# A change to a kernel

A Trainium2 kernel in raw Bass. Each change is traced through the code before it is run; then its result is given, and at the end why.

## The inputs

From the reference program:

~~~python
kernel_name = 'mk_xattn_ffn_d2_seqx_r4_a936d3'
~~~

The reference program's inputs, by name, type and shape:

~~~text
x: float32 [8, 256, 512]
ctx_2048: float32 [8, 256, 512]
mask_Bx1x2048_fk1: float32 [8, 1, 512]
mask_BxSx4224_bf0: bool [8, 256, 1056]
L0_xattn_Wq: float32 [256, 256]
L0_xattn_bq: float32 [256]
L0_xattn_Wk: float32 [256, 256]
L0_xattn_bk: float32 [256]
L0_xattn_Wv: float32 [256, 256]
L0_xattn_bv: float32 [256]
L0_ffn_weight1: bfloat16 [1408, 512]
L0_ffn_weight2: bfloat16 [1408, 512]
L0_ffn_weight3: bfloat16 [512, 1408]
L1_xattn_wq: float32 [512, 512]
L1_xattn_wk: float32 [512, 512]
L1_xattn_wv: float32 [512, 512]
L1_xattn_wo: float32 [512, 512]
L1_ffn_w1: float32 [1408, 512]
L1_ffn_w2: float32 [1408, 512]
L1_ffn_w3: float32 [512, 1408]
~~~

## The kernel

This version passes the check below. Parts that the changes do not touch are left out, as marked.

~~~python
from contextlib import ExitStack
import concourse.bass as bass
from concourse import mybir
F32 = mybir.dt.float32
BF16 = mybir.dt.bfloat16
FP16 = mybir.dt.float16
ALU = mybir.AluOpType
ACT = mybir.ActivationFunctionType
AX = mybir.AxisListType
P = 128
B = 8
S = 256
D = 512
F = 1408
DK = D // P
SK = S // P
FK = F // P
HEADS = 16
HD = S // HEADS
# ... lines 20 to 22 left out
NEG = 1.0e6
Q_PART = [0, 0, 0, 1, 1, 2]
K_PART = [0, 1, 2, 0, 1, 0]
MASK_ROW = len(Q_PART) * HD
MASK_ROWS = 9
MAX_ROW = MASK_ROW + MASK_ROWS
STACK = MAX_ROW + 3
LEVEL = [-1.0, -0.6953125, -0.5234375, -0.39453125, -0.28515625, -0.1845703125, -0.09130859375, 0.0,
         0.07958984375, 0.1611328125, 0.24609375, 0.337890625, 0.44140625, 0.5625, 0.72265625, 1.0]
FROM = [None, -0.84375, -0.60546875, -0.45703125, -0.337890625, -0.234375, -0.1376953125, -0.04541015625,
        0.0400390625, 0.12060546875, 0.2041015625, 0.29296875, 0.390625, 0.50390625, 0.64453125, 0.86328125]
QB = 64
BLOCKS = F * D // QB
BPP = BLOCKS // P
SP_P = 88
ROUND = 1.5 * 2.0 ** 23
XS = 1024.0
HS = 64.0
# ... lines 41 to 50 left out
class Chain:
    def __init__(self, eng, sem, base=0):
        self.eng, self.sem, self.base, self.n = eng, sem, base, 0
    def __call__(self, instruction):
        instruction.then_inc(self.sem, 1)
        self.n += 1
        self.eng.wait_ge(self.sem, self.base + self.n)
def make_tools(nc, ctx):
    def sb(name, shape, dt):
        return ctx.enter_context(nc.sbuf_tensor(name, shape, dt))
    def ps(name, shape, dt=F32):
        return ctx.enter_context(nc.psum_tensor(name, shape, dt))
    def sem(name):
        return ctx.enter_context(nc.semaphore(name))
    return sb, ps, sem
# ... lines 66 to 77 stand in the diff
        pk = sb("super_peak", [SP_P, 3, P], F32)
        ones = sb("ones", [P, P], F32)
        psum_ = sb("peak_sum", [SP_P, 3], F32)
        mean = sb("peak_mean", [SP_P, 3], BF16)
        cen = sb("centred", [SP_P, 3, P], BF16)
        top = sb("centred_peak", [SP_P, 6], F32)
        qf = sb("qf", [SP_P, 6], BF16)
        rq = sb("qf_inv", [SP_P, 6], F32)
# ... lines 86 to 297 stand in the diff
        wq = sb("wq", [P, SK, S], F32)
        wk = sb("wk", [P, SK, S], F32)
        wv = sb("wv", [P, SK, S], F32)
# ... lines 301 to 319 left out
        qf = [sb(f"qf{i}", [P, D], F32) for i in range(2)]
# ... lines 321 to 352 left out
        MISC = {
# ... lines 354 to 383 left out
        block = ctx.enter_context(nc.Block())
# ... lines 385 to 513 left out
                        x = nc.tensor.matmul(pM[0:3 * G, P * tt:P * (tt + 1)], nmp[:, :, :, tt], keep["identb"][:],
                                             start=True, stop=True)
# ... lines 516 to 779 left out
            nc.vector.tensor_scalar(bq4[:], bq[:], 0.25, None, ALU.mult).then_inc(s["bias"], 1)
# ... lines 781 to 812 left out
def dense_block(nc, keep, dram, A, out):
    with ExitStack() as ctx:
        sb, ps, sem = make_tools(nc, ctx)
# ... lines 816 to 824 left out
        xl = sb("xl", [P, DK, S], FP16)
        xt = sb("xt", [P, DK, S], F32)
# ... lines 827 to 839 stand in the diff
        v = [sb(f"v{h}", [P, SK, D], F32) for h in range(2)]
        cn = [sb(f"cn{h}", [P, SK, D], F32) for h in range(2)]
# ... lines 842 to 846 left out
        bias = sb("bias", [P, SK], F32)
        rsum = [sb(f"rsum{h}", [P, SK], F32) for h in range(2)]
        rinv = sb("rinv", [P, SK], F32)
        bank = [ps(f"double{i}", [P, 2, D]) for i in range(4)]
# ... lines 851 to 857 left out
        dve_did = sem("dve_did")
        ln_var = sem("ln_var2")
        ln_rstd = sem("ln_rstd2")
# ... lines 861 to 872 stand in the diff
        JOBS = (ups(0, 0) + [("turn", 0, 1, 0), ("down", 0, 0, 0)] + ups(0, 1)
                + [("turn", 1, 0, 0), ("down", 0, 1, 0), ("k", 1, 0, 0), ("q", 1, 0, 0), ("v", 1, 0, 0), ("turn", 1, 1, 0),
# ... lines 875 to 877 left out
                + ups(2, 0) + [("turn", 2, 1, 0), ("down", 2, 0, 0)] + ups(2, 1)
# ... lines 879 to 889 left out
        def at(n):
# ... lines 891 to 914 left out
        c_src = A["ctx"].rearrange("b (k p) d -> b p k d", p=P)
        ct_src = A["ctxt"].rearrange("b (k p) t -> b p k t", p=P)
# ... lines 917 to 923 stand in the diff
                sp.dma_start(wat[n][:], A[f"a1w{n}t"].rearrange("(k p) e -> p k e", p=P)).then_inc(w_in, 16)
            def contexts(it, h):
                sp.dma_start(cn[h][:], c_src[2 * it + h]).then_inc(c_in[h], 16)
                sp.dma_start(ct[h][:], ct_src[2 * it + h]).then_inc(c_in[h], 16)
            def body(it, last=False):
                for h in range(2):
                    wait(sp, made, made_at(it, find("av", 1, h)) - N)
                    contexts(it, h)
                for h in range(2):
                    sp.wait_ge(dve_did, dve_at(it, find("down", 2, h)) - (last and h == 1))
                    sp.dma_start(o_dst[2 * it + h], x[:, h]).then_inc(x_out[h], 16)
                    sp.wait_ge(x_out[h], 16 * (it + 1))
                    if not last:
                        sp.dma_start(x[:, h], x_src[2 * it + 2 + h]).then_inc(x_in[h], 16)
            body(0)
            with sp.Fori(1, B // 2 - 1) as it:
                body(it)
            body(B // 2 - 1, True)
        @block.tensor
        def _(pe):
            def turned_by(n):
                job = JOBS[n]
# ... lines 946 to 958 left out
            def turn(it, l, h, ps_, ln_no):
# ... lines 960 to 963 left out
                        y = nc.tensor.transpose(ps_[:, k // 2, c:c + P], xn[:, t, P * k:P * (k + 1)], keep["identf"][:])
                return y
            def product(it, job, ps_):
                kind, l, h, i = job
                if kind == "up":
                    if i == 0:
                        pe.wait_ge(dve_did, turn_count("dve", it, l, h))
                    w = keep["f0"] if l == 0 else keep["f1"]
                    f0, m = UPS[i]
                    for e in range(m):
                        for n in range(2):
                            for k in range(DK):
                                for part in (xh, xl):
                                    y = nc.tensor.matmul(ps_[:, e, S * n:S * (n + 1)], w[n][:, k, P * (f0 + e):P * (f0 + e + 1)],
                                                         part[:, k, :], start=(k == 0 and part is xh),
                                                         stop=(k == DK - 1 and part is xl))
# ... lines 980 to 986 stand in the diff
                        for r in range(parts):
                            for t in range(SK):
# ... lines 989 to 1025 left out
                if kind == "av":
                    pe.wait_ge(act_did, act_at(it, find("pt", 1, h)))
# ... lines 1028 to 1034 left out
                pe.wait_ge(act_did, act_at(it, find("av", 1, h)))
                for t in range(SK):
                    for k in range(DK):
# ... lines 1038 to 1052 stand in the diff
                        continue
                    free(it, n)
                    if job[0] == "turn":
# ... lines 1056 to 1065 left out
        def _(act):
            def part(it, n, job, count):
                kind, l, h, i = job
                src = bank[n % 4]
                act.wait_ge(made, count)
                flat = src[:].rearrange("p a b -> p (a b)")
# ... lines 1072 to 1102 left out
        def _(pool):
            nc.gpsimd.memset(halfpow[:], -0.5).then_inc(const, 1)
            pool.wait_ge(const, 1)
            def power(n):
                pool.wait_ge(ln_var, n + 1)
                wait(pool, ln_done, 2 * n)
                nc.gpsimd.tensor_tensor(rstd[:], mv[:, :, 1], halfpow[:], ALU.pow).then_inc(ln_rstd, 1)
            power(0)
            with pool.Fori(1, 3 * B) as n:
                power(n)
        @block.vector
        def _(dve):
            def norm(it, l, h, step):
# ... lines 1116 to 1133 left out
                for k in range(SK):
                    nc.vector.tensor_scalar(xn[:, k, :], x[:, h, k, :], mv[:, k, 0:1], rstd[:, k:k + 1],
                                            ALU.subtract, ALU.mult).then_inc(ln_done, 1)
            def part(it, n, job, count, acount, step):
                kind, l, h, i = job
                src = bank[n % 4]
                flat = src[:].rearrange("p a b -> p (a b)")
                if kind == "turn":
                    dve.wait_ge(act_did, acount)
                    nc.vector.scalar_tensor_tensor(xl[:].rearrange("p k t -> p (k t)"), flat, XS,
                                                   xh[:].rearrange("p k t -> p (k t)"), ALU.mult,
                                                   ALU.subtract).then_inc(dve_did, 1)
                elif kind == "up":
                    f0, m = UPS[i]
                    dve.wait_ge(act_did, acount)
                    a, b_ = src[:, 0:m, 0:S], src[:, 0:m, S:2 * S]
                    if i == 0:
                        o = find("down", l, 1 - h)
                        wait(dve, made, made_at(it, o) if h else made_at(it, o) - N)
# ... lines 1153 to 1162 stand in the diff
                        nc.vector.scalar_tensor_tensor(hid1[:, 1, f0:f0 + m, :], ga[:, 0:m], 0.5 * HS / XS,
                                                       hid1[:, 0, f0:f0 + m, :], ALU.mult,
# ... lines 1165 to 1171 stand in the diff
                elif kind == "s":
                    dve.wait_ge(made, count)
                    step(nc.vector.tensor_reduce(mx[:], src[:], AX.X, ALU.max, negate=True))
                    nc.vector.tensor_scalar(bias[:], mx[:], float(D) ** -0.5, None, ALU.mult).then_inc(dve_did, 1)
                else:
                    dve.wait_ge(made, count)
# ... lines 1178 to 1181 left out
                    y.then_inc(dve_did, 1)
                    dve.wait_ge(dve_did, dve_at(it, n))
# ... lines 1184 to 1208 stand in the diff
            lead = start.n
            def body(it, last=False, base=None):
                step = Chain(dve, chain, base)
                for n, job in enumerate(JOBS):
# ... lines 1213 to 1216 left out
                    kind, l, h, _ = job
                    if kind in ("down", "wo") and l < 2:
                        dve.wait_ge(dve_did, dve_at(it, n))
# ... lines 1220 to 1227 left out
def build(nc, A, out, stop_after=3):
    dram = {
        "peak": nc.dram_tensor("scr_peak", (3, BLOCKS), F32, kind="Internal").ap(),
        "rep": nc.dram_tensor("scr_rep", (3, BLOCKS), BF16, kind="Internal").ap(),
        "rowq": nc.dram_tensor("scr_rowq", (B, MASK_ROWS, D), BF16, kind="Internal").ap(),
        "rowk": nc.dram_tensor("scr_rowk", (B, MASK_ROWS + 3, D), BF16, kind="Internal").ap(),
        "q": nc.dram_tensor("scr_q", (B, 3, S, D), BF16, kind="Internal").ap(),
        "k": nc.dram_tensor("scr_k", (B, 3, S, D), BF16, kind="Internal").ap(),
        "x1": nc.dram_tensor("scr_x1", (B, S, D), F32, kind="Internal").ap(),
    }
    with ExitStack() as ctx:
        sb, ps, sem = make_tools(nc, ctx)
        keep = {
            "identf": sb("identf", [P, P], F32),
            "identb": sb("identb", [P, P], BF16),
            "f0": [sb("f0w1", [P, DK, F], BF16), sb("f0w2", [P, DK, F], BF16), sb("f0w3", [P, FK, D], BF16)],
            "f1": [sb("f1w1", [P, DK, F], BF16), sb("f1w2", [P, DK, F], BF16), sb("f1w3", [P, FK, D], BF16)],
        }
# ... lines 1246 to 1272 left out
    arrays, A = {}, {}
# ... lines 1274 to 1276 left out
        A[name] = nc.dram_tensor(f"in_{name}", a.shape, mybir.dt.from_np(a.dtype), kind="ExternalInput").ap()
# ... lines 1278 to 1281 left out
~~~

## The check

Each version is built for the chip and then run in the instruction-level simulator with its race detector on. The run must end, and the outputs must be finite and agree with the reference within bounds. A version can fail by a data race, a semaphore race, a deadlock, NaN or inf, wrong values, a read of memory that it has not written, or a refusal by the build. The simulator fills memory that was never written with NaN and refuses most reads of bytes that still belong to an earlier tile. The race detector takes semaphore waits and drains, with what follows from them, as order. Queue order serves between TensorE's matmuls and transposes, except in the row-tile case below; on another engine it does not order a compute instruction's write after an earlier compute instruction's read, whatever the distance. It also counts as data races, when nothing orders them, two engines on one PSUM bank and 32-partition quadrant, reads included; two matmuls from different row tiles of one tiling mode into one bank and quadrant; and two Pool instructions in which different Q7 cores both read or both write the same 16 partitions, the cores being counted from each operand's start partition. A wait on an engine's compute instruction covers its earlier compute instructions. Most reads of SBUF or PSUM bytes last written under another tensor's name are refused, padding included.

## Change 1, to the kernel above

~~~diff
--- before.py
+++ after.py
@@ -66,12 +66,25 @@
 def weights_block(nc, keep, dram, A):
     with ExitStack() as ctx:
         sb, ps, sem = make_tools(nc, ctx)
-        wn = [sb(f"w_natural{w}", [P, BPP * QB], BF16) for w in range(3)]
-        sc = sb("w_scaled", [P, BPP * QB], BF16)
-        up = sb("w_upper", [P, BPP * QB], BF16)
-        lo = sb("w_lower", [P, BPP * QB], BF16)
-        tm = sb("w_term", [P, BPP * QB], BF16)
-        wf = sb("w_float", [P, BPP * QB], F32)
+        WIDE = BPP * QB
+        UNIT = WIDE // 4
+        UB = BPP // 4
+        UNITS = 12
+        CHUNKS = ((0, 512), (512, 448), (960, 448))
+        ON_ACT = (2, 4, 7, 9, 12, 14)
+        ON_DVE = tuple(i for i in range(1, 16) if i not in ON_ACT)
+        NA, ND = len(ON_ACT), len(ON_DVE)
+        RING_A, RING_D = 6, 7
+        RISE = [None] + [LEVEL[i] - LEVEL[i - 1] for i in range(1, 16)]
+        OFFSET = LEVEL[0] + sum(RISE[i] for i in ON_ACT) / 2
+        MIX = [("d", 0), ("d", 1), ("a", 0), ("d", 2), ("a", 1), ("d", 3), ("d", 4), ("a", 2), ("d", 5), ("a", 3),
+               ("d", 6), ("a", 4), ("d", 7), ("d", 8), ("a", 5)]
+        wn = [sb(f"w_natural{w}", [P, WIDE], BF16) for w in range(3)]
+        wq = sb("w_quantised", [P, WIDE], BF16)
+        sd = sb("step_dve", [P, RING_D, UNIT], BF16)
+        sa = sb("step_act", [P, RING_A, UNIT], BF16)
+        diag = sb("level_diag", [P, 16, P], BF16)
+        edge = sb("level_edge", [P, NA], F32)
         peak = sb("block_peak", [P, 3, BPP], F32)
         rpeak = sb("block_peak_inv", [P, 3, BPP], F32)
         rep = sb("block_scale", [P, 3, BPP], BF16)
@@ -86,212 +99,358 @@
         qs = sb("q_scaler", [SP_P, 3, P], F32)
         dq = sb("dequantised", [SP_P, 3, P], BF16)
         rp = sb("rep_super", [SP_P, 3, P], BF16)
-        asum = sb("abs_sum", [P, 3], F32)
+        wf = sb("w_float", [P, 4, UNIT], F32)
+        asum = sb("abs_sum", [P, 3, 4], F32)
+        total = sb("abs_total", [P, 3], F32)
         thr = sb("threshold", [P, 3], F32)
         nthr = sb("neg_threshold", [P, 3], F32)
         mk = sb("mask_rows", [B, D], F32)
         mr = sb("mask_rest", [B, D], F32)
         rowq = sb("rows_q", [B, MASK_ROWS, D], BF16)
         rowk = sb("rows_k", [B, MASK_ROWS + 3, D], BF16)
+        acc = [ps(f"level{i}", [P, 3, 512]) for i in range(2)]
         pt = [ps(f"turned{i}", [P, 1024], BF16) for i in range(2)]
-        pm = ps("sums", [P, 512])
         w_in = [sem(f"w_in{w}") for w in range(3)]
-        wf_in = sem("wf_in")
         const_a = sem("const_a")
         const_b = sem("const_b")
+        edge_set = sem("edge_set")
+        diag_set = sem("diag_set")
         chain = sem("chain")
+        chain_p = sem("chain_pool")
         peak_done = sem("peak_done")
-        peak_out = sem("peak_out")
-        peak_in = sem("peak_in")
+        peak_out = [sem(f"peak_out{r}") for r in range(2)]
+        peak_in = [sem(f"peak_in{r}") for r in range(2)]
         sum_done = sem("sum_done")
+        wf_in = [sem(f"wf_in{c}") for c in range(4)]
+        abs_done = sem("abs_done")
+        gamma_pe = sem("gamma_pe")
+        gamma_read = sem("gamma_read")
+        tern = sem("tern")
         mean_pe = sem("mean_pe")
+        mean_read = sem("mean_read")
         rep_done = sem("rep_done")
-        rep_out = sem("rep_out")
-        rep_in = sem("rep_in")
-        scaled = sem("scaled")
-        wq_done = sem("wq_done")
+        rep_out = [sem(f"rep_out{r}") for r in range(2)]
+        rep_in = [sem(f"rep_in{r}") for r in range(2)]
+        clipped = sem("clipped")
+        d_made = sem("d_made")
+        a_made = sem("a_made")
+        d_used = sem("d_used")
+        a_used = sem("a_used")
+        unit_dve = sem("unit_dve")
         turned = sem("turned")
         turned_act = sem("turned_act")
-        turned_dve = sem("turned_dve")
-        abs_done = sem("abs_done")
-        gamma_pe = sem("gamma_pe")
-        tern = sem("tern")
         mask_in = sem("mask_in")
         mask_done = sem("mask_done")
         mask_out = sem("mask_out")
         nat = [A["f0w1"].rearrange("(i p) d -> p i d", p=P), A["f0w2"].rearrange("(i p) d -> p i d", p=P),
                A["f0w3"].rearrange("(i p) d -> p i d", p=P)]
-        tiles = [FK, FK, DK]
         width = [D, D, F]
+        GROUP = [(0, 1), (1, 3)]
         flt = [A["f1w1t"].rearrange("(k p) f -> p k f", p=P), A["f1w2t"].rearrange("(k p) f -> p k f", p=P),
                A["f1w3t"].rearrange("(k p) f -> p k f", p=P)]
+        f1 = [keep["f1"][t][:].rearrange("p k f -> p (k f)") for t in range(3)]
+        ABS_AFTER = {1: 0, 5: 1, 8: 2}
+        TERNARY_AFTER = {2: [(0, 0)], 3: [(0, 1), (0, 2)], 4: [(0, 3)], 6: [(1, 0), (1, 1)], 7: [(1, 2), (1, 3)],
+                         10: [(2, 0), (2, 1)], 11: [(2, 2), (2, 3)]}
+        def runs(c):
+            lo, hi = UNIT * c, UNIT * (c + 1)
+            return 1 + (lo % D > 0) + (hi % D > 0)
         def blocks_of(flat, w):
             return flat[w].rearrange("(i p j) -> p i j", p=P, j=width[w] // QB)
-        jobs = []
+        turns = []
         for w in range(3):
-            for k in range(width[w] // P):
-                for i in range(0, tiles[w], 8):
-                    jobs.append((w, k, i, min(8, tiles[w] - i)))
-        def on_dve(n):
-            return jobs[n][0] == 2 and n % 2 == 1
-        def first_of(w):
-            return [j[0] for j in jobs].index(w)
+            if w < 2:
+                for c0 in range(0, WIDE, 1024):
+                    m = min(1024, WIDE - c0) // P
+                    turns.append(("turn", w, c0, m, 4 * w + (c0 + P * m - 1) // UNIT))
+            else:
+                for i in range(4):
+                    turns.append(("turn", w, UNIT * i, 8, 8 + i))
+                    turns.append(("turn", w, UNIT * i + 1024, 3, 8 + i))
+        side = {u: [t for t in turns if t[4] == u - 2] for u in range(UNITS + 2)}
+        side[1] = [("mean", 0)]
+        side[3] = side[3] + [("mean", 1)]
+        for u, t in ((2, 0), (6, 1), (10, 2)):
+            side[u] = side[u] + [("gamma", t)]
+        sides = [t for u in range(UNITS + 2) for t in side[u]]
+        def turns_to(unit):
+            return sum(t[4] <= unit for t in turns)
+        def target(job):
+            _, w, c0, m, _ = job
+            if w < 2:
+                i = c0 // D
+                return keep["f0"][w][:].rearrange("p k (i c) -> p i k c", c=P)[:, i:i + m // DK, :, :]
+            i, k = c0 // UNIT, c0 % UNIT // P
+            return keep["f0"][2][:, k:k + m, P * i:P * (i + 1)]
+        def turned_view(job, n):
+            flat = pt[n % 2][:, 0:P * job[3]]
+            if job[1] < 2:
+                return flat.rearrange("p (i k c) -> p i k c", k=DK, c=P)
+            return flat.rearrange("p (k c) -> p k c", c=P)
+        def mean_of(n, m):
+            return pt[n % 2][0:SP_P, 0:2 * m].bitcast(F32)
+        def gamma_of(n):
+            return pt[n % 2][:, 0:8].bitcast(F32)
         with nc.Block() as block:
             @block.sync
             def _(sp):
-                sp.dma_start(mk[:], A["mask"].rearrange("b o t -> (b o) t")).then_inc(mask_in, 16)
                 for w in range(3):
                     sp.dma_start(wn[w][:].rearrange("p (i d) -> p i d", d=width[w]), nat[w]).then_inc(w_in[w], 16)
-                for w in range(3):
-                    sp.wait_ge(peak_done, w + 1)
-                    sp.dma_start(blocks_of(dram["peak"], w),
-                                 peak[:, w, :].rearrange("p (i j) -> p i j", j=width[w] // QB)).then_inc(peak_out, 16)
-                sp.wait_ge(peak_out, 48)
-                sp.dma_start(pk[:], dram["peak"].rearrange("w (p j) -> p w j", p=SP_P)).then_inc(peak_in, 16)
-                sp.wait_ge(rep_done, 1)
-                sp.dma_start(dram["rep"].rearrange("w (p j) -> p w j", p=SP_P), rp[:]).then_inc(rep_out, 16)
-                sp.wait_ge(rep_out, 16)
-                for v in range(3):
-                    sp.dma_start(rep[:, v, :].rearrange("p (i j) -> p i j", j=width[v] // QB),
-                                 blocks_of(dram["rep"], v)).then_inc(rep_in, 16)
+                    if w == 0:
+                        sp.dma_start(mk[:], A["mask"].rearrange("b o t -> (b o) t")).then_inc(mask_in, 16)
+                def floats(t):
+                    for c in range(4):
+                        if t:
+                            sp.wait_ge(tern, 4 * (t - 1) + c + 1)
+                        if t < 2:
+                            sp.dma_start(wf[:, c, :], flt[t][:, c, :]).then_inc(wf_in[c], 16)
+                        else:
+                            lo, hi = UNIT * c, UNIT * (c + 1)
+                            a, b = -(-lo // D), hi // D
+                            if lo < a * D:
+                                sp.dma_start(wf[:, c, 0:a * D - lo], flt[t][:, a - 1, lo - (a - 1) * D:D]).then_inc(wf_in[c], 16)
+                            sp.dma_start(wf[:, c, a * D - lo:b * D - lo].rearrange("p (k d) -> p k d", d=D),
+                                         flt[t][:, a:b, :]).then_inc(wf_in[c], 16)
+                            if b * D < hi:
+                                sp.dma_start(wf[:, c, b * D - lo:UNIT], flt[t][:, b, 0:hi - b * D]).then_inc(wf_in[c], 16)
+                floats(0)
+                for r, (v0, v1) in enumerate(GROUP):
+                    for v in range(v0, v1):
+                        sp.wait_ge(peak_done, v + 1)
+                        sp.dma_start(blocks_of(dram["peak"], v),
+                                     peak[:, v, :].rearrange("p (i j) -> p i j", j=width[v] // QB)).then_inc(peak_out[r], 16)
+                    sp.wait_ge(peak_out[r], 16 * (v1 - v0))
+                    sp.dma_start(pk[:, v0:v1, :],
+                                 dram["peak"][v0:v1].rearrange("w (p j) -> p w j", p=SP_P)).then_inc(peak_in[r], 16)
+                    sp.wait_ge(rep_done, r + 1)
+                    sp.dma_start(dram["rep"][v0:v1].rearrange("w (p j) -> p w j", p=SP_P),
+                                 rp[:, v0:v1, :]).then_inc(rep_out[r], 16)
+                    sp.wait_ge(rep_out[r], 16)
+                    for v in range(v0, v1):
+                        sp.dma_start(rep[:, v, :].rearrange("p (i j) -> p i j", j=width[v] // QB),
+                                     blocks_of(dram["rep"], v)).then_inc(rep_in[r], 16)
+                floats(1)
+                floats(2)
                 sp.wait_ge(mask_done, 1)
                 sp.dma_start(dram["rowq"], rowq[:]).then_inc(mask_out, 16)
                 sp.dma_start(dram["rowk"], rowk[:]).then_inc(mask_out, 16)
                 sp.wait_ge(mask_out, 32)
             @block.gpsimd
             def _(pool):
+                nc.gpsimd.memset(keep["identb"][:], 0.0).then_inc(const_a, 1)
                 nc.gpsimd.memset(keep["identf"][:], 0.0).then_inc(const_a, 1)
-                nc.gpsimd.memset(keep["identb"][:], 0.0).then_inc(const_a, 1)
-                nc.gpsimd.memset(ones[:], 1.0).then_inc(const_b, 1)
                 pool.wait_ge(const_a, 2)
-                for t in (keep["identf"], keep["identb"]):
+                for t in (keep["identb"], keep["identf"]):
                     nc.gpsimd.affine_select(out=t[:], in_=t[:], compare_op=ALU.not_equal, fill=1.0, base=0,
                                             pattern=[[-1, P]], channel_multiplier=1).then_inc(const_b, 1)
-            @block.scalar
-            def _(act):
-                def absolute(w):
-                    act.wait_ge(tern, w) if w else None
-                    act.dma_start(wf[:].rearrange("p (k f) -> p k f", k=flt[w].shape[1]), flt[w]).then_inc(wf_in, 16)
-                    act.wait_ge(wf_in, 16 * (w + 1))
-                    nc.scalar.activation(keep["f0"][2][:].rearrange("p f d -> p (f d)"), wf[:], ACT.Abs,
-                                         accum_out=asum[:, w:w + 1]).then_inc(abs_done, 1)
-                absolute(0)
-                for w in range(3):
-                    if w < 2:
-                        absolute(w + 1)
-                    for n, (v, k, i, m) in enumerate(jobs):
-                        if v == w and not on_dve(n):
-                            act.wait_ge(turned, n + 1)
-                            nc.scalar.activation(keep["f0"][w][:, k, P * i:P * (i + m)], pt[n % 2][:, 0:P * m],
-                                                 ACT.Copy).then_inc(turned_act, 1)
-            @block.tensor
-            def _(pe):
-                pe.wait_ge(const_b, 3)
-                def total(w):
-                    pe.wait_ge(abs_done, w + 1)
-                    if w:
-                        pe.wait_ge(scaled, w)
-                    nc.tensor.matmul(pm[:, w:w + 1], ones[:], asum[:, w:w + 1],
-                                     start=True, stop=True).then_inc(gamma_pe, 1)
-                total(0)
-                pe.wait_ge(sum_done, 1)
-                nc.tensor.matmul(pm[0:SP_P, 8:11], ones[0:SP_P, 0:SP_P], psum_[:],
-                                 start=True, stop=True).then_inc(mean_pe, 1)
-                for n, (w, k, i, m) in enumerate(jobs):
-                    if w < 2 and first_of(w) == n:
-                        total(w + 1)
-                    pe.wait_ge(wq_done, w + 1)
-                    if n >= 2:
-                        before = sum(on_dve(o) == on_dve(n - 2) for o in range(n - 1))
-                        pe.wait_ge(turned_dve if on_dve(n - 2) else turned_act, before)
-                    src = lo[:].rearrange("p (i d) -> p i d", d=width[w])
-                    for e in range(m):
-                        last = nc.tensor.transpose(pt[n % 2][:, P * e:P * (e + 1)],
-                                                   src[:, i + e, P * k:P * (k + 1)], keep["identb"][:])
-                    last.then_inc(turned, 1)
-            @block.vector
-            def _(dve):
-                step = Chain(dve, chain)
-                dve.wait_ge(mask_in, 16)
-                nc.vector.memset(rowq[:, 0:3, :], 1.0)
-                step(nc.vector.memset(rowk[:, MASK_ROWS:MASK_ROWS + 3, :], 1.0))
+                for n, i in enumerate(ON_ACT):
+                    nc.gpsimd.memset(edge[:, n:n + 1], abs(FROM[i]) * 2.0 ** -11 - FROM[i]).then_inc(edge_set, 1)
+                nc.gpsimd.memset(ones[:], 1.0).then_inc(const_b, 1)
+                step = Chain(pool, chain_p)
+                def copy(a, src):
+                    return nc.gpsimd.tensor_scalar(a, src, 1.0, 0.0, ALU.mult, ALU.add)
+                nc.gpsimd.memset(rowq[:, 0:3, :], 1.0)
+                step(nc.gpsimd.memset(rowk[:, MASK_ROWS:MASK_ROWS + 3, :], 1.0))
+                pool.wait_ge(mask_in, 16)
                 def parts(src, a, b, c):
-                    step(nc.vector.tensor_copy(a, src))
-                    step(nc.vector.tensor_tensor(mr[:], src, a, ALU.subtract))
-                    step(nc.vector.tensor_copy(b, mr[:]))
-                    step(nc.vector.tensor_tensor(c, mr[:], b, ALU.subtract))
+                    step(copy(a, src))
+                    step(nc.gpsimd.tensor_tensor(mr[:], src, a, ALU.subtract))
+                    step(copy(b, mr[:]))
+                    step(nc.gpsimd.tensor_tensor(c, mr[:], b, ALU.subtract))
                 parts(mk[:], rowk[:, 3, :], rowk[:, 4, :], rowk[:, 5, :])
-                step(nc.vector.tensor_scalar(mk[:], mk[:], -1.0, NEG, ALU.add, ALU.mult))
+                step(nc.gpsimd.tensor_scalar(mk[:], mk[:], -1.0, NEG, ALU.add, ALU.mult))
                 parts(mk[:], rowk[:, 0, :], rowk[:, 1, :], rowk[:, 2, :])
                 for dst, src in ((rowk[:, 6, :], rowk[:, 3, :]), (rowk[:, 7, :], rowk[:, 4, :]),
                                  (rowk[:, 8, :], rowk[:, 3, :]), (rowq[:, 3, :], rowk[:, 0, :]),
                                  (rowq[:, 4, :], rowk[:, 0, :]), (rowq[:, 5, :], rowk[:, 0, :]),
                                  (rowq[:, 6, :], rowk[:, 1, :]), (rowq[:, 7, :], rowk[:, 1, :])):
-                    nc.vector.tensor_copy(dst, src)
-                nc.vector.tensor_copy(rowq[:, 8, :], rowk[:, 2, :]).then_inc(mask_done, 1)
-                for w in range(3):
+                    step(copy(dst, src))
+                copy(rowq[:, 8, :], rowk[:, 2, :]).then_inc(mask_done, 1)
+            @block.scalar
+            def _(act):
+                def take(n):
+                    job = sides[n]
+                    if job[0] != "turn":
+                        return
+                    act.wait_ge(turned, sum(t[0] == "turn" for t in sides[:n + 1]))
+                    nc.scalar.activation(target(job), turned_view(job, n), ACT.Copy).then_inc(turned_act, 1)
+                act.wait_ge(edge_set, NA)
+                taken = 0
+                for u in range(UNITS):
+                    w, q = u // 4, u % 4
+                    act.wait_ge(clipped, u + 1)
+                    for j in range(NA):
+                        n = NA * u + j
+                        if n >= RING_A:
+                            act.wait_ge(a_used, n - RING_A + 1)
+                        nc.scalar.activation(sa[:, n % RING_A, :], wn[w][:, UNIT * q:UNIT * (q + 1)], ACT.Sign,
+                                             bias=edge[:, j:j + 1]).then_inc(a_made, 1)
+                    if u:
+                        for job in side[u - 1]:
+                            take(taken)
+                            taken += 1
+                    if u in ABS_AFTER:
+                        t = ABS_AFTER[u]
+                        for c in range(4):
+                            act.wait_ge(wf_in[c], 32 + 16 * runs(c) if t == 2 else 16 * (t + 1))
+                            nc.scalar.activation(f1[2][:, UNIT * c:UNIT * (c + 1)], wf[:, c, :], ACT.Abs,
+                                                 accum_out=asum[:, t, c:c + 1]).then_inc(abs_done, 1)
+                while taken < len(sides):
+                    take(taken)
+                    taken += 1
+            @block.tensor
+            def _(pe):
+                pe.wait_ge(const_b, 3)
+                done = 0
+                def side_job(u, n):
+                    job = sides[n]
+                    if n >= 2:
+                        old = sides[n - 2]
+                        upto = [t[0] for t in sides[:n - 1]]
+                        pe.wait_ge({"turn": turned_act, "mean": mean_read, "gamma": gamma_read}[old[0]], upto.count(old[0]))
+                    if job[0] == "gamma":
+                        pe.wait_ge(abs_done, 4 * (job[1] + 1))
+                        nc.tensor.matmul(gamma_of(n), ones[:], asum[:, job[1], :], start=True, stop=True).then_inc(gamma_pe, 1)
+                        return
+                    if job[0] == "mean":
+                        v0, v1 = GROUP[job[1]]
+                        pe.wait_ge(sum_done, job[1] + 1)
+                        nc.tensor.matmul(mean_of(n, v1 - v0), ones[0:SP_P, 0:SP_P], psum_[:, v0:v1],
+                                         start=True, stop=True).then_inc(mean_pe, 1)
+                        return
+                    _, w, c0, m, unit = job
+                    pe.wait_ge(unit_dve, unit + 1)
+                    for e in range(m):
+                        last = nc.tensor.transpose(pt[n % 2][:, P * e:P * (e + 1)],
+                                                   wq[:, c0 + P * e:c0 + P * (e + 1)], keep["identb"][:])
+                    last.then_inc(turned, 1)
+                pe.wait_ge(diag_set, 1)
+                for u in range(UNITS):
+                    if u >= 2:
+                        pe.wait_ge(unit_dve, u - 1)
+                    for at, (eng, j) in enumerate(MIX):
+                        if eng == "d":
+                            n = ND * u + j
+                            pe.wait_ge(d_made, n + 1)
+                            tile, used, level = sd[:, n % RING_D, :], d_used, ON_DVE[j]
+                        else:
+                            n = NA * u + j
+                            pe.wait_ge(a_made, n + 1)
+                            tile, used, level = sa[:, n % RING_A, :], a_used, ON_ACT[j]
+                        for c, (c0, m) in enumerate(CHUNKS):
+                            x = nc.tensor.matmul(acc[u % 2][:, c, 0:m], diag[:, level, :], tile[:, c0:c0 + m],
+                                                 start=(at == 0), stop=(at == len(MIX) - 1))
+                        x.then_inc(used, 1)
+                        if at in (5, 10, 13) and len(side[u]) > (5, 10, 13).index(at):
+                            side_job(u, done)
+                            done += 1
+                for u in (UNITS, UNITS + 1):
+                    for _ in side[u]:
+                        side_job(u, done)
+                        done += 1
+            @block.vector
+            def _(dve):
+                step = Chain(dve, chain)
+                dve.wait_ge(const_b, 1)
+                for i in range(1, 16):
+                    x = nc.vector.tensor_scalar(diag[:, i, :], keep["identb"][:],
+                                                RISE[i] / 2 if i in ON_ACT else RISE[i], None, ALU.mult)
+                x.then_inc(diag_set, 1)
+                def peaks(w):
                     dve.wait_ge(w_in[w], 16)
                     nc.vector.tensor_reduce(peak[:, w, :], wn[w][:].rearrange("p (n e) -> p n e", e=QB), AX.X, ALU.max,
                                             apply_absolute_value=True).then_inc(peak_done, 1)
-                def ternary(w):
-                    dve.wait_ge(gamma_pe, w + 1)
-                    step(nc.vector.tensor_scalar(thr[:, w:w + 1], pm[:, w:w + 1], 0.5 / (F * D), 0.5e-8,
-                                                 ALU.mult, ALU.add))
-                    step(nc.vector.tensor_scalar(nthr[:, w:w + 1], thr[:, w:w + 1], -1.0, None, ALU.mult))
-                    step(nc.vector.tensor_scalar(tm[:], wf[:], nthr[:, w:w + 1], None, ALU.is_lt))
-                    nc.vector.scalar_tensor_tensor(keep["f1"][w][:].rearrange("p k f -> p (k f)"), wf[:],
-                                                   thr[:, w:w + 1], tm[:], ALU.is_gt, ALU.subtract).then_inc(tern, 1)
-                    dve.wait_ge(tern, w + 1)
-                ternary(0)
-                dve.wait_ge(peak_in, 16)
-                step(nc.vector.reciprocal(rpeak[:], peak[:]))
-                nc.vector.tensor_reduce(psum_[:], pk[:], AX.X, ALU.add).then_inc(sum_done, 1)
-                dve.wait_ge(mean_pe, 1)
-                step(nc.vector.tensor_scalar(mean[:], pm[0:SP_P, 8:11], 1.0 / BLOCKS, None, ALU.mult))
-                mean_b = mean[:].unsqueeze(2).broadcast_to([SP_P, 3, P])
-                step(nc.vector.tensor_tensor(cen[:], pk[:], mean_b, ALU.subtract))
-                cen6 = cen[:].rearrange("p w (s j) -> p (w s) j", j=QB)
-                step(nc.vector.tensor_reduce(top[:], cen6, AX.X, ALU.max, apply_absolute_value=True))
-                step(nc.vector.reciprocal(rq[:], top[:]))
-                step(nc.vector.tensor_scalar(qf[:], rq[:], 128.0, None, ALU.mult))
-                qs6 = qs[:].rearrange("p w (s j) -> p (w s) j", j=QB)
-                dq6 = dq[:].rearrange("p w (s j) -> p (w s) j", j=QB)
-                step(nc.vector.tensor_tensor(dq6, cen6, qf[:].unsqueeze(2).broadcast_to([SP_P, 6, QB]), ALU.mult))
-                step(nc.vector.tensor_scalar(qs[:], dq[:], ROUND, ROUND, ALU.add, ALU.subtract))
-                step(nc.vector.tensor_scalar(qs[:], qs[:], -128.0, 127.0, ALU.max, ALU.min))
-                step(nc.vector.tensor_copy(top[:], qf[:]))
-                step(nc.vector.reciprocal(rq[:], top[:]))
-                step(nc.vector.tensor_tensor(dq6, qs6, rq[:].unsqueeze(2).broadcast_to([SP_P, 6, QB]), ALU.mult))
-                nc.vector.tensor_tensor(rp[:], dq[:], mean_b, ALU.add).then_inc(rep_done, 1)
-                for w in range(3):
-                    by = rpeak[:, w, :].unsqueeze(2).broadcast_to([P, BPP, QB])
-                    nc.vector.tensor_tensor(sc[:].rearrange("p (n e) -> p n e", e=QB),
-                                            wn[w][:].rearrange("p (n e) -> p n e", e=QB), by, ALU.mult).then_inc(scaled, 1)
-                    dve.wait_ge(scaled, w + 1)
-                    step(nc.vector.tensor_scalar(sc[:], sc[:], -1.0, None, ALU.max))
-                    step(nc.vector.tensor_scalar(up[:], sc[:], FROM[8], LEVEL[8], ALU.is_ge, ALU.mult))
-                    for i in range(9, 16):
-                        step(nc.vector.tensor_scalar(tm[:], sc[:], FROM[i], LEVEL[i], ALU.is_ge, ALU.mult))
-                        step(nc.vector.tensor_tensor(up[:], up[:], tm[:], ALU.max))
-                    if w:
-                        dve.wait_ge(turned, first_of(w))
-                    step(nc.vector.tensor_scalar(lo[:], sc[:], FROM[1], LEVEL[0], ALU.is_lt, ALU.mult))
-                    for i in range(1, 7):
-                        step(nc.vector.tensor_scalar(tm[:], sc[:], FROM[i + 1], LEVEL[i], ALU.is_lt, ALU.mult))
-                        step(nc.vector.tensor_tensor(lo[:], lo[:], tm[:], ALU.min))
-                    step(nc.vector.tensor_tensor(up[:], up[:], lo[:], ALU.add))
-                    dve.wait_ge(rep_in, 48)
-                    by = rep[:, w, :].unsqueeze(2).broadcast_to([P, BPP, QB])
-                    nc.vector.tensor_tensor(lo[:].rearrange("p (n e) -> p n e", e=QB),
-                                            up[:].rearrange("p (n e) -> p n e", e=QB), by, ALU.mult).then_inc(wq_done, 1)
-                    if w < 2:
-                        ternary(w + 1)
-                    for n, (v, k, i, m) in enumerate(jobs):
-                        if v == w and on_dve(n):
-                            dve.wait_ge(turned, n + 1)
-                            nc.vector.tensor_copy(keep["f0"][w][:, k, P * i:P * (i + m)],
-                                                  pt[n % 2][:, 0:P * m]).then_inc(turned_dve, 1)
-                dve.wait_ge(turned_dve, sum(map(on_dve, range(len(jobs)))))
+                    dve.wait_ge(peak_done, w + 1)
+                    step(nc.vector.reciprocal(rpeak[:, w, :], peak[:, w, :]))
+                def prepare(u):
+                    w, q = u // 4, u % 4
+                    part = wn[w][:, UNIT * q:UNIT * (q + 1)]
+                    by = rpeak[:, w, UB * q:UB * (q + 1)].unsqueeze(2).broadcast_to([P, UB, QB])
+                    step(nc.vector.tensor_tensor(part.rearrange("p (n e) -> p n e", e=QB),
+                                                 part.rearrange("p (n e) -> p n e", e=QB), by, ALU.mult))
+                    nc.vector.tensor_scalar(part, part, -1.0, None, ALU.max).then_inc(clipped, 1)
+                    dve.wait_ge(clipped, u + 1)
+                def steps(u):
+                    w, q = u // 4, u % 4
+                    for j in range(ND):
+                        n = ND * u + j
+                        if n >= RING_D:
+                            dve.wait_ge(d_used, n - RING_D + 1)
+                        nc.vector.tensor_scalar(sd[:, n % RING_D, :], wn[w][:, UNIT * q:UNIT * (q + 1)],
+                                                FROM[ON_DVE[j]], None, ALU.is_ge).then_inc(d_made, 1)
+                def scalers(r):
+                    v0, v1 = GROUP[r]
+                    n = v1 - v0
+                    dve.wait_ge(peak_in[r], 16)
+                    nc.vector.tensor_reduce(psum_[:, v0:v1], pk[:, v0:v1, :], AX.X, ALU.add).then_inc(sum_done, 1)
+                    dve.wait_ge(mean_pe, r + 1)
+                    at = sides.index(("mean", r))
+                    nc.vector.tensor_scalar(mean[:, v0:v1], mean_of(at, n), 1.0 / BLOCKS, None,
+                                            ALU.mult).then_inc(mean_read, 1)
+                    dve.wait_ge(mean_read, r + 1)
+                    mean_b = mean[:, v0:v1].unsqueeze(2).broadcast_to([SP_P, n, P])
+                    step(nc.vector.tensor_tensor(cen[:, v0:v1, :], pk[:, v0:v1, :], mean_b, ALU.subtract))
+                    two = slice(2 * v0, 2 * v1)
+                    cen6 = cen[:, v0:v1, :].rearrange("p w (s j) -> p (w s) j", j=QB)
+                    qs6 = qs[:, v0:v1, :].rearrange("p w (s j) -> p (w s) j", j=QB)
+                    dq6 = dq[:, v0:v1, :].rearrange("p w (s j) -> p (w s) j", j=QB)
+                    step(nc.vector.tensor_reduce(top[:, two], cen6, AX.X, ALU.max, apply_absolute_value=True))
+                    step(nc.vector.reciprocal(rq[:, two], top[:, two]))
+                    step(nc.vector.tensor_scalar(qf[:, two], rq[:, two], 128.0, None, ALU.mult))
+                    step(nc.vector.tensor_tensor(dq6, cen6, qf[:, two].unsqueeze(2).broadcast_to([SP_P, 2 * n, QB]), ALU.mult))
+                    step(nc.vector.tensor_scalar(qs[:, v0:v1, :], dq[:, v0:v1, :], ROUND, ROUND, ALU.add, ALU.subtract))
+                    step(nc.vector.tensor_scalar(qs[:, v0:v1, :], qs[:, v0:v1, :], -128.0, 127.0, ALU.max, ALU.min))
+                    step(nc.vector.tensor_copy(top[:, two], qf[:, two]))
+                    step(nc.vector.reciprocal(rq[:, two], top[:, two]))
+                    step(nc.vector.tensor_tensor(dq6, qs6, rq[:, two].unsqueeze(2).broadcast_to([SP_P, 2 * n, QB]), ALU.mult))
+                    nc.vector.tensor_tensor(rp[:, v0:v1, :], dq[:, v0:v1, :], mean_b, ALU.add).then_inc(rep_done, 1)
+                def dequantise(u):
+                    w, q = u // 4, u % 4
+                    dve.wait_ge(a_used, NA * (u + 1))
+                    dve.wait_ge(rep_in[min(w, 1)], 16 if w == 0 else 32)
+                    if u >= 4:
+                        dve.wait_ge(turned, turns_to(u - 4))
+                    a = acc[u % 2]
+                    by = rep[:, w, UB * q:UB * (q + 1)]
+                    out = wq[:, UNIT * q:UNIT * (q + 1)]
+                    nc.vector.scalar_tensor_tensor(out[:, 0:512].rearrange("p (n e) -> p n e", e=QB),
+                                                   a[:, 0, :].rearrange("p (n e) -> p n e", e=QB), OFFSET,
+                                                   by[:, 0:8].unsqueeze(2).broadcast_to([P, 8, QB]), ALU.add, ALU.mult)
+                    nc.vector.scalar_tensor_tensor(out[:, 512:1408].rearrange("p (a n e) -> p a n e", a=2, e=QB),
+                                                   a[:, 1:3, 0:448].rearrange("p a (n e) -> p a n e", e=QB), OFFSET,
+                                                   by[:, 8:22].rearrange("p (a n) -> p a n", a=2).unsqueeze(3)
+                                                   .broadcast_to([P, 2, 7, QB]), ALU.add, ALU.mult).then_inc(unit_dve, 1)
+                def ternary(t, c):
+                    if c == 0:
+                        dve.wait_ge(gamma_pe, t + 1)
+                        nc.vector.tensor_reduce(total[:, t:t + 1], gamma_of(sides.index(("gamma", t))), AX.X,
+                                                ALU.add).then_inc(gamma_read, 1)
+                        dve.wait_ge(gamma_read, t + 1)
+                        step(nc.vector.tensor_scalar(thr[:, t:t + 1], total[:, t:t + 1], 0.5 / (F * D), 0.5e-8,
+                                                     ALU.mult, ALU.add))
+                        step(nc.vector.tensor_scalar(nthr[:, t:t + 1], thr[:, t:t + 1], -1.0, None, ALU.mult))
+                    out = f1[t][:, UNIT * c:UNIT * (c + 1)]
+                    step(nc.vector.tensor_scalar(out, wf[:, c, :], nthr[:, t:t + 1], None, ALU.is_lt))
+                    nc.vector.scalar_tensor_tensor(out, wf[:, c, :], thr[:, t:t + 1], out, ALU.is_gt,
+                                                   ALU.subtract).then_inc(tern, 1)
+                peaks(0)
+                for u in range(UNITS):
+                    if u >= 2:
+                        dequantise(u - 2)
+                    if u == 4:
+                        scalers(1)
+                    prepare(u)
+                    steps(u)
+                    if u == 1:
+                        scalers(0)
+                        peaks(1)
+                    if u == 2:
+                        peaks(2)
+                    for t, c in TERNARY_AFTER.get(u, []):
+                        ternary(t, c)
+                dequantise(UNITS - 2)
+                dequantise(UNITS - 1)
+                dve.wait_ge(unit_dve, UNITS)
 def head_attention_block(nc, keep, dram, A):
     with ExitStack() as ctx:
         sb, ps, sem = make_tools(nc, ctx)
@@ -827,13 +986,7 @@
         th = sb("th", [P, 2, S], F32)
         ga = sb("gate", [P, 2, S], F32)
         hv = sb("hv", [P, 2, S], F32)
-        hid0 = sb("hid0", [P, 2, FK, S], FP16)
-        rep_rows = sb("rep_rows", [SP_P, 2, P], BF16)
-        rep_top = sb("rep_top", [SP_P, 2], F32)
-        rep_two = sb("rep_two", [1, 2], F32)
-        hid_one = sb("hid_one", [1, 1], F32)
-        one_row = sb("one_row", [1, P], F32)
-        hid_scale = sb("hid_scale", [P, 2], F32)
+        hid0 = sb("hid0", [P, 3, FK, S], BF16)
         hid1 = sb("hid1", [P, 2, FK, S], FP16)
         qt = sb("qt", [P, DK, S], F32)
         kt = sb("kt", [P, DK, S], F32)
@@ -861,12 +1014,6 @@
         ln_done = sem("ln_done2")
         chain = sem("dve_chain")
         chain_a = sem("act_chain")
-        rep_in = sem("rep_in2")
-        rep_peaked = sem("rep_peaked")
-        rep_turned = sem("rep_turned")
-        scale_one = sem("scale_one")
-        scale_all = sem("scale_all")
-        scale_done = sem("scale_done")
         UPS = [(f, min(2, FK - f)) for f in range(0, FK, 2)]
         def ups(l, h):
             return [("up", l, h, n) for n in range(len(UPS))]
@@ -917,7 +1064,6 @@
         block = ctx.enter_context(nc.Block())
         @block.sync
         def _(sp):
-            sp.dma_start(rep_rows[:], dram["rep"][0:2].rearrange("w (p j) -> p w j", p=SP_P)).then_inc(rep_in, 16)
             for h in range(2):
                 sp.dma_start(x[:, h], x_src[h]).then_inc(x_in[h], 16)
             for n in ("q", "k", "v", "o"):
@@ -980,7 +1126,7 @@
                     return y
                 if kind == "down":
                     w = (keep["f0"] if l == 0 else keep["f1"])[2]
-                    hid, parts = (hid0, 2) if l == 0 else (hid1, 2)
+                    hid, parts = (hid0, 3) if l == 0 else (hid1, 2)
                     for f in range(FK):
                         if f % 2 == 0:
                             pe.wait_ge(dve_did, dve_at(it, find("up", l, h, f // 2)))
@@ -1038,15 +1184,7 @@
                         y = nc.tensor.matmul(ps_[:, t, :], oT[:, k, P * t:P * (t + 1)], wat["o"][:, k, :],
                                              start=(k == 0), stop=(k == DK - 1))
                 return y
-            pe.wait_ge(rep_peaked, 1)
-            for w in range(2):
-                y = nc.tensor.matmul(bank[3][0:1, 0, P * w:P * w + SP_P], rep_top[:, w:w + 1],
-                                     keep["identf"][0:SP_P, 0:SP_P], start=True, stop=True)
-            y.then_inc(rep_turned, 1)
-            pe.wait_ge(scale_one, 1)
-            nc.tensor.matmul(bank[3][:, 1, 0:1], one_row[:], hid_one[:], start=True, stop=True).then_inc(scale_all, 1)
             turn(0, 0, 0, bank[(N - 2) % 4], 2).then_inc(made, 1)
-            pe.wait_ge(scale_done, 1)
             def body(it, last=False):
                 for n, job in enumerate(JOBS):
                     if last and job == ("turn", 0, 0, 0):
@@ -1153,10 +1291,11 @@
                     if l == 0:
                         step(nc.vector.scalar_tensor_tensor(ga[:, 0:m], th[:, 0:m], 1.0, a, ALU.add, ALU.mult))
                         step(nc.vector.tensor_tensor(hv[:, 0:m], ga[:, 0:m], b_, ALU.mult))
-                        step(nc.vector.tensor_scalar(hid0[:, 0, f0:f0 + m, :], hv[:, 0:m], hid_scale[:, 0:1], None, ALU.mult))
-                        nc.vector.scalar_tensor_tensor(hid0[:, 1, f0:f0 + m, :], hv[:, 0:m], hid_scale[:, 0:1],
-                                                       hid0[:, 0, f0:f0 + m, :], ALU.mult,
-                                                       ALU.subtract).then_inc(dve_did, 1)
+                        step(nc.vector.tensor_copy(hid0[:, 0, f0:f0 + m, :], hv[:, 0:m]))
+                        step(nc.vector.tensor_tensor(ga[:, 0:m], hv[:, 0:m], hid0[:, 0, f0:f0 + m, :], ALU.subtract))
+                        step(nc.vector.tensor_copy(hid0[:, 1, f0:f0 + m, :], ga[:, 0:m]))
+                        nc.vector.tensor_tensor(hid0[:, 2, f0:f0 + m, :], ga[:, 0:m], hid0[:, 1, f0:f0 + m, :],
+                                                ALU.subtract).then_inc(dve_did, 1)
                     else:
                         step(nc.vector.scalar_tensor_tensor(ga[:, 0:m], th[:, 0:m], 1.0, b_, ALU.add, ALU.mult))
                         step(nc.vector.tensor_scalar(hid1[:, 0, f0:f0 + m, :], ga[:, 0:m], 0.5 * HS / XS, None, ALU.mult))
@@ -1165,7 +1304,7 @@
                                                        ALU.subtract).then_inc(dve_did, 1)
                 elif kind == "down":
                     dve.wait_ge(made, count)
-                    s_ = hid_scale[:, 1:2] if l == 0 else 1.0 / HS
+                    s_ = 0.5 / (XS * XS) if l == 0 else 1.0 / HS
                     nc.vector.scalar_tensor_tensor(x[:, h].rearrange("p a b -> p (a b)"), flat, s_,
                                                    x[:, h].rearrange("p a b -> p (a b)"), ALU.mult,
                                                    ALU.add).then_inc(dve_did, 1)
@@ -1184,25 +1323,6 @@
             carry = Carrier(nc.vector, vjunk)
             start = Chain(dve, chain)
             start(nc.vector.memset(vjunk[:], 0.0))
-            start(nc.vector.memset(one_row[:], 1.0))
-            dve.wait_ge(rep_in, 16)
-            nc.vector.tensor_reduce(rep_top[:], rep_rows[:], AX.X, ALU.max,
-                                    apply_absolute_value=True).then_inc(rep_peaked, 1)
-            dve.wait_ge(rep_turned, 1)
-            turned = bank[3][0:1, 0, 0:2 * P].rearrange("p (w j) -> p w j", w=2)
-            start(nc.vector.tensor_reduce(rep_two[:], turned[:, :, 0:SP_P], AX.X, ALU.max))
-            start(nc.vector.tensor_tensor(hid_one[:], rep_two[:, 0:1], rep_two[:, 1:2], ALU.mult))
-            start(nc.vector.tensor_scalar(hid_one[:], hid_one[:], 1.0e-30, None, ALU.max))
-            start(nc.vector.reciprocal(hid_one[:], hid_one[:]))
-            bits = hid_one[:].bitcast(mybir.dt.int32)
-            start(nc.vector.tensor_scalar(bits, bits, 0x7F800000, None, ALU.bitwise_and))
-            nc.vector.tensor_scalar(hid_one[:], hid_one[:], 2.0 ** 14 / (2.0 * (XS * D) ** 2), None,
-                                    ALU.mult).then_inc(scale_one, 1)
-            dve.wait_ge(scale_all, 1)
-            start(nc.vector.tensor_copy(hid_scale[:, 0:1], bank[3][:, 1, 0:1]))
-            start(nc.vector.reciprocal(hid_scale[:, 1:2], hid_scale[:, 0:1]))
-            nc.vector.tensor_scalar(hid_scale[:, 1:2], hid_scale[:, 1:2], 0.5 / (XS * XS), None,
-                                    ALU.mult).then_inc(scale_done, 1)
             norm(0, 0, 0, start)
             part(0, N - 2, JOBS[N - 2], 1, 1, start)
             norm(0, 0, 1, start)
~~~

### Trace

1. Hunks in order.
 - `weights_block` declarations: WIDE = 88·64 = 5632, UNIT = 1408, UB = 22, 12 units. New tiles are `wq`, rings `sd` (7 slots) and `sa` (6 slots), `diag`, `edge` and `total`. `wf` becomes 4 chunks. PSUM is `acc` 2×3 banks plus `pt` 2×1 bank.
 - `weights_block` body: every queue is rewritten. The lists `turns`, `side` and `sides` are new, with semaphores `d_made/a_made/d_used/a_used`, `clipped`, `unit_dve`, `mean_read`, `gamma_read` and `turned_act`. Mask rows move to Pool.
 - `dense_block` tiles: `hid0` becomes 3 bf16 parts, and the hidden scale tiles and semaphores go.
 - `dense_block` sync and PE: the `rep_rows` load, two small matmul groups in `bank[3]` and the wait on `scale_done` go. `down` uses 3 parts for l = 0.
 - `dense_block` vector: the split of `hv` is rewritten, `s_` is constant, and the scale prologue goes.

2. Space in `weights_block`, bytes per partition: wn 33792, wq 11264, sd 19712, sa 16896, diag 4096, edge 24, peak+rpeak+rep 2640, pk 1536, ones 512, psum_+mean 18, cen 768, top+qf+rq 60, qs 1536, dq+rp 1536, wf 22528, asum+total+thr+nthr 84, mk+mr 4096, rowq 9216, rowk 12288. These make 142602. `keep` adds 512+256+67584 = 68352, giving 210954. The Trainium skill's SBUF page gives about 208 KiB usable (212992), so about 2 KB remain, enough for rounding of a dozen small tiles. PSUM uses 6+2 = 8 banks, exactly full.

3. Loads of `wf` for t = 2. Does the count match `32 + 16 * runs(c)`? c=0: pieces 1024+384, runs 2. c=1: 128+1024+256, runs 3. c=2: 256+1024+128, runs 3. c=3: 384+1024, runs 2. Each agrees. Reloading chunk c waits for `tern`, which follows both the ACT and the DVE read.

4. Rings. For u=1, DVE's last step n=17 waits `d_used` ≥ 11. PE stops at at=5 for mean 0, having used 9+4 = 13 tiles. DVE therefore reaches `scalers(0)`, raises `sum_done`, and PE resumes. For u=3, the second side job (mean 1, at=10) waits `sum_done` ≥ 2. DVE gets there at u=4 through `dequantise(2)`, which needs `a_used` ≥ 18, already reached. No cycle forms in either place.

5. `wq` reuse: turn c0=1024 is assigned to unit 1 but also reads columns 1024..1407 of unit 0. `dequantise(4)` waits only for `turns_to(0)` = 1 turn. Is that a race? It also does `dve.wait_ge(a_used, NA * (u + 1))` = 30. PE reached that after u=4, and the turn was issued in u=3. A wait on PE's matmul covers PE's earlier compute instructions, so the read is ordered.

6. Side lists. Turns per unit: units 0..3 give 1,1,2,2, units 4..7 give 1,1,2,2, and units 8..11 give 2 each. So side[1]=[mean], side[2]=[turn,gamma], side[3]=[turn,mean], side[4] and side[5] 2 turns each, side[6]=[turn,gamma], side[7] 1 turn, side[8] and side[9] 2 turns each, and side[10]=[turn,turn,gamma]. Indices before side[10]: 1+2+2+2+2+2+1+2+2 = 16. Turns before it: 1+1+2+2+1+1+2+2 = 12.

7. `pt` reuse: job n waits for the reader of n−2. With at most two jobs in a unit, n−2 lies in an earlier unit's list. ACT takes side[u−1] in its trip u after six signs, which need `a_used` up to 6u, and PE has finished unit u−1 by then. Trips through u=9 therefore close. Gamma 1 (u=6, at=10) waits for side[5]'s second turn, which ACT takes in its trip 6, after signs that need `clipped` ≥ 7. DVE raises that in `prepare(6)`, before `ternary(1, 0)`.

8. Does the three-job list at u=10 close too? Gamma 2 is n=18, placed at at=13. Its `old` is `sides[16]`, the first turn of the same side[10], so PE executes `pe.wait_ge(turned_act, 13)`. Up to its trip u=10, ACT has run `for job in side[u - 1]` only through side[9], giving `turned_act` = 12. The thirteenth copy comes in ACT's trip u=11.

9. What does trip u=11 need first? `act.wait_ge(clipped, u + 1)` = 12. `clipped` = 12 is raised by DVE in `prepare(11)`. Before that, DVE at u=10 runs `TERNARY_AFTER[10]` = [(2,0),(2,1)], and `ternary(2, 0)` begins with `dve.wait_ge(gamma_pe, 3)`. `gamma_pe` = 3 is the increment of the very matmul that PE holds back. The cycle is PE → `turned_act` 13 → ACT → `clipped` 12 → DVE → `gamma_pe` 3 → PE.

10. Could ACT take the turn earlier? The `while taken < len(sides)` tail is after all units, so it cannot. A second cycle exists as well. Sign j=5 of u=11 is n=71 and waits `a_used` ≥ 66, while PE stopped at at=13 has used 60+5 = 65. The sixth tile comes at at=14, behind the blocked gamma. No timing avoids either cycle.

11. Ordering before u=10: `sd`/`sa` rewrites follow `d_used`/`a_used`. `acc[u % 2]` is restarted after `unit_dve` ≥ u−1, raised by the second read of `dequantise(u-2)`. The f32 mean and gamma views of `pt` are read under `mean_pe`/`gamma_pe` and released by `mean_read`/`gamma_read`. Abs scratch in `f1[2]` is overwritten by `ternary(2)` only after `gamma_pe` 3. Pool mask work all starts at partition 0 and is chained. None of these fails first.

12. `dense_block`: hv = (th+1)·a·b carries XS², and `s_ = 0.5 / (XS * XS)` undoes it. The three bf16 parts are chained by `step`. The last part reads `ga` unwaited, and the next `up` rewrites `ga` after `dve.wait_ge(act_did, acount)`. Whether ACT's writer of `th` waits on `dve_did` stands in left-out lines. The point lies after the hang in any case.

13. Weighing: the only certain fault is the three-way wait at unit 10, met in the first block on every schedule. The forecast is a deadlock, with PE held before gamma 2, ACT before unit 11's signs and DVE before the third ternary.

Verdict before the run: it deadlocks (chance of passing: 3 in 100).

### Result

The version deadlocked.

~~~text
DeadlockException: Deadlock detected!
simulate(): machine quiescent with 12 timeline(s) still parked — deadlock:
  Core 0: DVE waits for PE, PE waits for ACT, ACT waits for DVE.
  The program has branches, so an instruction said to be still to come may never run.
  Core 0: DVE is stuck at I-1698 (TensorReduce, kernel.py:426): gamma_pe (Sem120) is 2 and must be >= 3. PE I-1187 (Matmult, kernel.py:313) would add 1, but comes 1 instruction after I-1186, where PE is stuck.
  Core 0: PE is stuck at I-1186 (EventSemaphore, just before kernel.py:313): turned_act (Sem137) is 12 and must be >= 13. ACT I-364 (Activation, kernel.py:276) would add 1, but comes 7 instructions after I-351, where ACT is stuck; 7 more instructions would add to it.
  Core 0: ACT is stuck at I-351 (EventSemaphore, just before kernel.py:286): clipped (Sem130)
~~~

## Trying a fix

Steps 8 and 9 found this fault: gamma_pe at 2 is DVE's wait in ternary(2, 0), turned_act at 12 of 13 is PE's before gamma 2, and clipped, whose value is cut off, is ACT's before unit 11. Gamma must stop waiting for a turn of its own list.

~~~diff
--- before.py
+++ after.py
@@ -172,5 +172,5 @@
         side[3] = side[3] + [("mean", 1)]
         for u, t in ((2, 0), (6, 1), (10, 2)):
-            side[u] = side[u] + [("gamma", t)]
+            side[u] = [("gamma", t)] + side[u]
         sides = [t for u in range(UNITS + 2) for t in side[u]]
         def turns_to(unit):
~~~

Gamma 2 becomes n=16 and needs turned_act 11, from a copy in ACT's trip 10. The third job, n=18, needs gamma_read 3, which ternary(2, 0) supplies without ACT. PE then reaches at=14, so ACT's sign n=71 can follow. Gammas 0 and 1 also move to at=5; their abs_done counts come from trips 1 and 5. No space changes. The risk lies in later races and in the untested dense_block, whose total space and accumulation stand in left-out lines. Chance of passing: 77 in 100.

The patched version passed the check.

The run confirms that the circular wait is gone and the kernel ends with right values; it was not run on a chip. The patch cures the fault and keeps the change. It also moves gammas 0 and 1, which did not hang; no run tested the unit 10 move alone. "Gamma must stop waiting for a turn of its own list" is too strong: ACT could instead copy that turn before its wait for `clipped` 12.

## Why change 1 failed

With two `pt` buffers, job n waits for the reader of job n−2, and ACT reads `side[u]` only in trip u+1. If a next trip exists, a third job in one list may therefore not wait for a turn of that list while DVE's way to the next `prepare` needs that job. Nor may it wait so at `at` = 13, whatever DVE needs: ACT's sixth sign of the next trip comes before the copy and needs the tile that PE uses at `at` = 14. The rule comes from the code's waits on in-order queues. Before the change the sums had their own tile `pm`, outside the `pt` ring.

On a chip the waits are equally unsatisfiable, and the Trainium skill's page on debugging hangs names such waits as a cause of hangs; not run there.

The trace in hindsight. The forecast was right, with the real cause. Steps 8 and 9 decided it, and the message bears them out. Step 1 is wrong in a point that does not matter here: it lists `turned_act` among the new semaphores, but the diff shows it as an unchanged line. The sums recount: 210954 bytes, index 18, 12 turns before `side[10]`. Step 10's second cycle follows from the code but is not named by the message; the patched version lacks it, since there the job at `at` = 13 is job 18, which waits for DVE's `gamma_read` and not for a copy in ACT's trip 11. The pass also settles in the simulator the closures on `wq` reuse and the `acc` banks. Step 12 left open whether the rewrite of `ga` is ordered after its last read, which rests on ACT's waits in unprinted lines; the checker accepted it in the patched version.

To carry over. When side jobs share a two-buffer ring and their reader lags one trip, check every trip holding three or more jobs: the third waits for the first of its own trip. Follow that reader's waits back through each engine to the job being held.
